# A change to a kernel

A Trainium2 kernel in raw Bass. Each change is traced through the code before it is run; then its result is given, and at the end why.

## The inputs

From the reference program:

~~~python
kernel_name = 'mk_xattn_seq_d4_seqx_r8_eb9bf3'
~~~

The reference program's inputs, by name, type and shape:

~~~text
x: float32 [8, 100, 256]
ctx_1024: float32 [8, 1444, 128]
pos_1xS: int32 [1, 100]
mask_BxS2_bk0: bool [8, 1444]
mask_BxS_ik0: int32 [8, 100]
L0_xattn_ln_q_g: float32 [256]
L0_xattn_ln_q_b: float32 [256]
L0_xattn_Wq: float32 [256, 1024]
L0_xattn_Wkv: float32 [128, 2048]
L0_xattn_Wo: float32 [1024, 256]
L0_xattn_attn_gate: float32 [1]
L0_xattn_ln_ff_g: float32 [256]
L0_xattn_ln_ff_b: float32 [256]
L0_xattn_W1: float32 [256, 1024]
L0_xattn_W2: float32 [1024, 256]
L0_xattn_ff_gate: float32 [1]
L1_xattn_ln_in_w: float32 [256]
L1_xattn_ln_post_attn_w: float32 [256]
L1_xattn_ln_post_cross_w: float32 [256]
L1_xattn_v_qkv: float32 [256, 768]
L1_xattn_l_qkv: float32 [256, 768]
L1_xattn_v_dense: float32 [256, 256]
L1_xattn_l_dense: float32 [256, 256]
L1_xattn_cq_w: float32 [256, 128]
L1_xattn_ckv_w: float32 [128, 256]
L1_xattn_cdense_w: float32 [128, 256]
L1_xattn_v_gate: float32 [256, 688]
L1_xattn_v_up: float32 [256, 688]
L1_xattn_v_down: float32 [688, 256]
L1_xattn_l_gate: float32 [256, 688]
L1_xattn_l_up: float32 [256, 688]
L1_xattn_l_down: float32 [688, 256]
L2_xattn_W_mem: float32 [256, 128]
L2_xattn_W_gate: float32 [256, 512]
L2_xattn_b_gate: float32 [256]
L2_xattn_norm_w: float32 [256]
L3_xattn_W_mem: float32 [256, 128]
L3_xattn_W_gate: float32 [256, 512]
L3_xattn_b_gate: float32 [256]
L3_xattn_norm_w: float32 [256]
~~~

## The kernel

This version passes the check below. Parts that the changes do not touch are left out, as marked.

~~~python
import numpy as np
import concourse.bass as bass
from concourse import mybir
from contextlib import ExitStack
FP32 = mybir.dt.float32
FP32R = mybir.dt.float32r
U8 = mybir.dt.uint8
I32 = mybir.dt.int32
ALU = mybir.AluOpType
ACT = mybir.ActivationFunctionType
AX = mybir.AxisListType
P = 128
B, S, D = 8, 100, 256
T = B * S
HALF = T // 2
C = D // P
SK, DM = 1444, 128
# ... lines 18 to 25 left out
CHUNKS = 12
# ... lines 27 to 34 left out
WIDE = dict(groups=[[128] * 4, [128] * 3, [128] * 3, [128, 128, 64]],
            q_pieces=[(0, 3), (3, 6), (6, 8), (8, 11), (11, 14), (14, 16)],
            tiles=[[c] for c in range(CHUNKS)], ring=3, item_slots=8, c_slot=3, rb_slot=8)
NARROW = dict(groups=[[S]], q_pieces=[(0, 1)],
              tiles=[[0, 1, 2, 3], [4, 5, 6, 7], [8, 9], [10, 11]], ring=2, item_slots=3, c_slot=1, rb_slot=3)
ATTS = [dict(WIDE, kind=0, c_pieces=2), dict(WIDE, kind=1, c_pieces=1),
# ... lines 41 to 44 left out
def batch_counts(a):
    nu = sum(len(g) for g in a["groups"])
    ng, nt, nq = len(a["groups"]), len(a["tiles"]), len(a["q_pieces"])
    return dict(raw_t=16, raw_n=32, raw_m=16 if a["kind"] == 0 else 0, q_in=16,
                t_hi=1, n_hi=1, t_lo=1, n_lo=1, bias=1 if a["kind"] == 0 else 0,
                qbd=1 if a["kind"] == 1 else 0, q_mm=nq, q_hi=nq, q_lo=nq,
# ... lines 51 to 53 left out
COUNTS = [batch_counts(a) for a in ATTS]
STARTED_BY = dict(sync=["raw_t", "raw_n", "raw_m", "q_in"],
                  vector=["t_hi", "n_hi", "bias", "q_lo", "s_neg", "nmax", "rden", "pt_lo", "o_ev"],
                  gpsimd=["t_lo", "n_lo", "qbd", "diag"],
                  scalar=["q_hi", "p_exp", "pt_hi", "rb_sb", "c_ev"],
                  tensor=["q_mm", "s_mm", "t_mm", "pv_mm", "rb_mm", "c_mm"])
def build_layers(nc, ins, out):
    ctx = ExitStack()
    with ctx:
# ... lines 63 to 68 left out
        wide = sb("wide", [P, 7, SK])
# ... lines 70 to 74 left out
        nhi = sb("nhi", [P, 2, CHUNKS, DM], FP32R)
        nlo = sb("nlo", [P, 2, CHUNKS, DM], FP32R)
# ... lines 77 to 87 left out
        vm = sb("vm", [P, T])
        cossin = sb("cossin", [P, 2, S])
        late = sb("late", [P, SK // 4])
        tgate = sb("tgate", [P, 2])
        negmin3 = sb("negmin3", [P, 7, 3])
        negmax = sb("negmax", [P, 7])
        den = sb("den", [P, 7])
        rdn = sb("rdn", [P, 7])
        ps = ctx.enter_context(nc.psum_tensor("ps", [P, 8, 512], FP32))
        mask_u8 = late[:, :].bitcast(U8)
        rot = late[:, 0:P]
        causal = late[0:S, P:P + S]
        raw = work[:, 0:1536]
        outT = work[:, 1536:3136]
        bias = work[:, 3136:6024].rearrange("p (j k) -> p j k", j=2)
# ... lines 103 to 108 stand in the diff
        rstd = work[:, 7936:8736]
        vtok = work[0:S, 6336:8384].rearrange("p (b d) -> p b d", b=B)
        wflat = wide[:, :, :].rearrange("p u k -> p (u k)")
        wq = wflat[:, 0:2048].rearrange("p (c n) -> p c n", c=C)
        wo = wflat[:, 0:2048].rearrange("p (c n) -> p c n", c=8)
        w1 = wflat[:, 2048:4096].rearrange("p (c n) -> p c n", c=C)
        w2 = wflat[:, 4096:6144].rearrange("p (c n) -> p c n", c=8)
        wqkv = wflat[:, 6144:9216].rearrange("p (e c n) -> p e c n", e=2, c=C)
        wcq = wflat[:, 9216:9472].rearrange("p (c n) -> p c n", c=C)
        wdn1 = wflat[:, 0:1024].rearrange("p (e c n) -> p e c n", e=2, c=C)
        kbd = wflat[:, 1024:4224].rearrange("p (j h q) -> p j h q", j=2, h=HEADS)
        sself = wflat[0:S, 4224:5824].rearrange("p (h q) -> p h q", h=HEADS)
        wgu = wflat[:, 0:5504].rearrange("p (g e c n) -> p g e c n", g=2, e=2, c=C)
        wdown = wflat[:, 5504:8576].rearrange("p (e c n) -> p e c n", e=2, c=FC1)
        gsilu = wflat[:, 8576:9376].rearrange("p (j t) -> p j t", j=2)
# ... lines 124 to 138 left out
        ctok = big[0:S, 7 * T + 512:7 * T + 768]
        cq = big[:, 0:T]
        cT = big[:, T:2 * T]
        qbd1 = big[:, 4 * T:6 * T]
        hexp = big[:, 0:12 * HALF].rearrange("p (e c t) -> p e c t", e=2, c=FC1)
        mc = big[:, 0:2 * T].rearrange("p (c t) -> p c t", c=C)
        gate = big[:, 2 * T:4 * T].rearrange("p (c t) -> p c t", c=C)
        ctxT = xn
        rotated = work[:, 4736:5536].rearrange("p (j t) -> p j t", j=2)
        postab = rbc[0:S, 0, 0:2 * P]
        pos_i = rbc[:, 0, 256:356].bitcast(I32)
        pos_f = rbc[:, 1, 100:200]
        pos_neg = rbc[:, 1, 200:300]
        onehot = rbc[0:S, 1, 0:S]
        tt_i = big[:, 0:T].bitcast(I32)
# ... lines 154 to 159 stand in the diff
        passed = {n: sem(f"passed_{n}") for n in ("loads", "scores")}
        load_consts = sem("load_consts")
        load_x = sem("load_x")
        load_w0 = sem("load_w0")
        load_wo = sem("load_wo")
        load_w12 = sem("load_w12")
        load_qkv = sem("load_qkv")
        load_w1att = sem("load_w1att")
        load_d1 = sem("load_d1")
        load_rot = sem("load_rot")
        load_cd = sem("load_cd")
        load_gu = sem("load_gu")
        load_down = sem("load_down")
        load_w23 = sem("load_w23")
        consts = sem("consts")
# ... lines 175 to 180 left out
        norm_ok = sem("norm_ok")
        gates_ok = sem("gates_ok")
        DENSE = ["q0", "o0", "f1", "f2", "qk", "rt", "vt", "d1", "cq", "cd", "gu", "dn", "g2", "g3"]
        mm = {n: sem(f"{n}_mm") for n in DENSE}
        ev = {n: sem(f"{n}_ev") for n in DENSE}
# ... lines 186 to 215 left out
        base = [{n: LEAD + B * sum(COUNTS[m][n] for m in range(l)) for n in A} for l in range(5)]
# ... lines 217 to 221 left out
        def wait(eng, l, name, i, j, k=0):
            eng.wait_ge(A[name], at(l, name, i, j, k))
        def carry_wait(eng, name):
            eng.sem_inc(passed[name], 1)
        def next_batch(i, j):
            return i, j + 1
        def plan(a, k, nxt):
            groups = a["groups"]
            last = k == len(groups) - 1
            ng = 0 if last else k + 1
            items = [("s", ng, u, j) for u in range(len(groups[ng])) for j in range(3)] if nxt or not last else []
            q_items = [("q", x) for x in range(len(a["q_pieces"]))] if nxt else []
            if last and len(groups) == 1:
                items = q_items + items
            elif k == len(groups) - 2:
# ... lines 237 to 239 left out
        def unit_index(a, g, u):
            return sum(len(x) for x in a["groups"][:g]) + u
        def unit_col(a, g, u):
            return sum(sum(x) for x in a["groups"][:g]) + sum(a["groups"][g][:u])
        def slot_of(a, g, u, j):
            odd = (g if len(a["groups"]) > 1 else j) % 2
# ... lines 246 to 250 left out
            return next(x + 1 for x in range(len(a["q_pieces"])) if q_cols(a, x)[1] >= min(col, q_cols(a, len(a["q_pieces"]) - 1)[1]))
        def s_cols(a):
            return P if a["kind"] < 2 else S
        block = ctx.enter_context(nc.Block())
        @block.sync
        def _(sp):
            for n in STARTED_BY["sync"]:
                sp.sem_inc(A[n], LEAD)
            sp.dma_start(x[:, :, :], ins["xT"]).then_inc(load_x, 16)
            for dst, src in [(vec[:, :], ins["vec"]), (ident[:, :], ins["ident"]),
                             (hmask8[:, :], ins["hmask8"]), (hmask16[:, :], ins["hmask16"]),
                             (tgate[:, :], ins["gates"].partition_broadcast(P)),
                             (postab, ins["postab"]), (pos_i, ins["pos"].partition_broadcast(P)),
                             (tt_i, ins["tt"].partition_broadcast(P))]:
                sp.dma_start(dst, src).then_inc(load_consts, 16)
# ... lines 266 to 280 stand in the diff
                            wait(sp, l, "q_mm", i, j - 1, 0)
                        carry_wait(sp, "loads")
                        if l == 0:
                            sp.dma_start(qb[:, j, :].rearrange("p (c t) -> p c t", c=8),
                                         big8[:, :, bass.ds(b * S, S)]).then_inc(A["q_in"], 16)
                        elif l == 1:
                            sp.dma_start(qb[:, j, 0:S], cq[:, bass.ds(b * S, S)]).then_inc(A["q_in"], 16)
                        else:
                            sp.dma_start(qb[:, j, 0:2 * S].rearrange("p (c t) -> p c t", c=C),
                                         x[:, :, bass.ds(b * S, S)]).then_inc(A["q_in"], 16)
                        if l == 0:
                            wait(sp, l, "bias", i, j - 1, 1)
# ... lines 293 to 308 stand in the diff
            sp.dma_start(w2, ins["w2"]).then_inc(load_w12, 16)
            for e in range(2):
                sp.dma_start(wqkv[:, e, :, :], ins["qkv"][e]).then_inc(load_qkv, 16)
            sp.dma_start(wcq, ins["wcq"]).then_inc(load_qkv, 16)
            sp.wait_ge(A["bias"], done(0, "bias"))
            sp.dma_start(rot, ins["rot"]).then_inc(load_rot, 16)
            sp.dma_start(causal, ins["causal"]).then_inc(load_rot, 16)
            sp.wait_ge(A["c_mm"], done(0, "c_mm"))
            sp.dma_start(wck, ins["wck"]).then_inc(load_w1att, 16)
            sp.dma_start(wcv, ins["wcv"]).then_inc(load_w1att, 16)
            sp.wait_ge(mm["o0"], 4)
            for e in range(2):
                sp.dma_start(wdn1[:, e, :, :], ins["dense1"][e]).then_inc(load_d1, 16)
            sp.wait_ge(rope, 16)
            sp.wait_ge(ev["vt"], 8)
            with sp.Fori(0, B // 2) as i:
                for j in range(2):
                    b = sp.snap(i * 2 + j)
                    sp.wait_ge(sa_ctt, i * 2 + (LEAD + j - 1))
                    carry_wait(sp, "loads")
# ... lines 329 to 336 stand in the diff
                for e in range(2):
                    sp.dma_start(wgu[:, g, e, :, :], ins["gu"][g, e]).then_inc(load_gu, 16)
            for e in range(2):
                sp.dma_start(wdown[:, e, 0:FC1 - 1, :], ins["down"][e, 0:(FC1 - 1) * P, :]
                             .rearrange("(c p) n -> p c n", p=P)).then_inc(load_down, 16)
                sp.dma_start(wdown[0:FF1 % P, e, FC1 - 1, :], ins["down"][e, (FC1 - 1) * P:FF1, :])\
                  .then_inc(load_down, 16)
            for l in (2, 3):
                if l == 2:
                    sp.wait_ge(mm["cd"], 4)
                else:
                    sp.wait_ge(mm["g2"], 4)
# ... lines 349 to 359 stand in the diff
        @block.tensor
        def _(pe):
            for n in STARTED_BY["tensor"]:
                pe.sem_inc(A[n], LEAD)
            pe.sem_inc(sa_ctt, LEAD)
            def bank(t, m):
                return ps[:, 4 * t + m % 4, 0:HALF]
            def half(ap, t):
                return ap[:, t * HALF:(t + 1) * HALF]
            def norm(n, centre):
                if centre:
                    for t in range(2):
                        if n == 0:
                            pe.wait_ge(load_x, 16)
                            pe.wait_ge(consts, 1)
                        else:
                            pe.wait_ge(ev["o0"], 2 * t + 2)
# ... lines 377 to 384 left out
            def dense(name, tiles, operands, ready):
                for t in range(2):
                    ready(t)
                    for m in range(tiles):
                        if m >= 4:
                            pe.wait_ge(ev[name], t * tiles + m - 3)
# ... lines 391 to 395 left out
            def attention(l):
                a = ATTS[l]
                groups, tiles, ring = a["groups"], a["tiles"], a["ring"]
                nu = sum(len(g) for g in groups)
                nq, nt, ngr = len(a["q_pieces"]), len(tiles), len(groups)
                def q_piece(i, j, xq):
# ... lines 402 to 409 left out
                    elif xq == 0:
# ... lines 411 to 419 left out
                    elif l == 1:
# ... lines 421 to 425 left out
                    last.then_inc(A["q_mm"], 1)
                def s_piece(i, j, g, u, jj):
# ... lines 428 to 433 left out
                    if n == 0:
                        wait(pe, l, "t_lo", i, j, 1)
# ... lines 436 to 447 left out
                def t_tile(i, j, k, c):
                    tt = k * nt + c
                    if c == 0:
                        wait(pe, l, "p_exp", i, j, unit_index(a, k, len(groups[k]) - 1) + 1)
# ... lines 452 to 454 left out
                    for ch in tiles[c]:
                        kr, ks = chunk_rows(ch), chunk_start(ch)
                        for u, rows in enumerate(groups[k]):
                            src = wide[0:rows, slot_of(a, k, u, j), ks:ks + kr]
# ... lines 459 to 461 left out
                def pv_tile(i, j, k, c):
                    p = j % 2
                    tt = k * nt + c
                    if c == 0:
                        wait(pe, l, "n_lo", i, j, 1)
                        wait(pe, l, "o_ev", i, j, k)
                    wait(pe, l, "pt_lo", i, j, tt + 1)
                    w = sum(groups[k])
                    for n, ch in enumerate(tiles[c]):
                        kr = chunk_rows(ch)
                        for r, (lh, rh) in enumerate([(nhi, pthi), (nhi, ptlo), (nlo, pthi)]):
                            last = pe.matmul(ps[:, 6, 0:w], lh[0:kr, p, ch, :],
                                             rh[0:kr, tt % ring, n * w:(n + 1) * w],
                                             start=ch == 0 and r == 0, stop=ch == CHUNKS - 1 and r == 2)
                    last.then_inc(A["pv_mm"], 1)
                def rb(i, j, k):
                    wait(pe, l, "diag", i, j, unit_index(a, k, len(groups[k]) - 1) + 1)
# ... lines 479 to 483 left out
                    for u, rows in enumerate(groups[k]):
# ... lines 485 to 488 left out
                def c_piece(i, j, xq):
                    if xq == 0:
                        wait(pe, l, "o_ev", i, j, ngr)
                        wait(pe, l, "rb_sb", i, j, ngr)
# ... lines 493 to 500 left out
                    elif l == 1:
# ... lines 502 to 514 left out
                def step(i, j, k, nxt, before=None):
                    last = k == ngr - 1
                    items = plan(a, k, nxt)
                    for s in range(nt + 2):
                        if s < nt:
                            t_tile(i, j, k, s)
                        for at_slot, it in items:
                            if at_slot == s:
                                item(*(next_batch(i, j) if last or it[0] == "q" else (i, j)), it)
                        if s >= 2:
                            pv_tile(i, j, k, s - 2)
                        if before is not None and s - a["c_slot"] in range(a["c_pieces"]):
                            c_piece(*before, s - a["c_slot"])
                        if s == a["rb_slot"]:
                            rb(i, j, k)
                for xq in range(nq):
                    q_piece(0, 0, xq)
                for u in range(len(groups[0])):
                    for jj in range(3):
                        s_piece(0, 0, 0, u, jj)
                step(0, 0, 0, True)
                with pe.Fori(0, B // 2 - 1) as i:
                    for j in range(2):
                        for k in range(1, ngr):
                            step(i, j, k, True)
                        step(i, j + 1, 0, True, before=(i, j))
                for j in range(2):
                    for k in range(1, ngr):
                        step(B // 2 - 1, j, k, j == 0)
                    if j == 0:
                        step(B // 2 - 1, 1, 0, False, before=(B // 2 - 1, 0))
                for xq in range(a["c_pieces"]):
                    c_piece(B // 2 - 1, 1, xq)
# ... lines 548 to 552 left out
            def ready(t):
                pe.wait_ge(norm_ok, 2 * t + 2)
                if t == 0:
                    pe.wait_ge(load_w0, 48)
                    pe.wait_ge(cossin_ok, 1)
            dense("q0", 8, lambda t, m: [(wq[:, c, m * P:(m + 1) * P], half(xn[:, c, :], t)) for c in range(C)], ready)
            pe.wait_ge(ev["q0"], 16)
            attention(0)
            def ready(t):
                pe.wait_ge(A["c_ev"], done(0, "c_ev"))
                pe.wait_ge(load_wo, 16)
            dense("o0", 2, lambda t, m: [(wo[:, c, m * P:(m + 1) * P], half(big8[:, c, :], t)) for c in range(8)], ready)
            norm(1, True)
            def ready(t):
                pe.wait_ge(norm_ok, 4 + 2 * t + 2)
                pe.wait_ge(load_w12, 32)
            dense("f1", 8, lambda t, m: [(w1[:, c, m * P:(m + 1) * P], half(xn[:, c, :], t)) for c in range(C)], ready)
            def ready(t):
                pe.wait_ge(ev["f1"], 8 * t + 8)
            dense("f2", 2, lambda t, m: [(w2[:, c, m * P:(m + 1) * P], half(big8[:, c, :], t)) for c in range(8)], ready)
# ... lines 573 to 575 left out
            def ready(t):
                pe.wait_ge(xe_l, t + 1)
                pe.wait_ge(load_qkv, 48)
            dense("qk", 4, lambda t, m: experts(wqkv, t, m), ready)
            for b in range(B):
                if b % 4 == 0:
                    pe.wait_ge(ev["qk"], 4 * (b // 4) + 4)
# ... lines 583 to 587 left out
            def ready(t):
                pe.wait_ge(ev["vt"], 4 * t + 4)
                pe.wait_ge(load_rot, 32)
            dense("rt", 4, lambda t, m: [(rot, half(qk[:, m, :], t))], ready)
# ... lines 592 to 620 left out
            with pe.Fori(0, B // 2 - 1) as i:
# ... lines 622 to 624 left out
            sa_scores(B // 2 - 1, 1)
            sa_rest(B // 2 - 1, 0)
            sa_rest(B // 2 - 1, 1)
            def ready(t):
                pe.wait_ge(xe_l, 2 + t + 1)
                pe.wait_ge(load_d1, 32)
            dense("d1", 2, lambda t, m: experts(wdn1, t, m), ready)
            norm(3, False)
            def ready(t):
                pe.wait_ge(norm_ok, 12 + 2 * t + 2)
            dense("cq", 1, lambda t, m: [(wcq[:, c, :], half(xn[:, c, :], t)) for c in range(C)], ready)
            pe.wait_ge(ev["cq"], 2)
# ... lines 637 to 639 left out
            def ready(t):
                pe.wait_ge(A["c_ev"], done(1, "c_ev"))
                pe.wait_ge(load_cd, 16)
            dense("cd", 2, lambda t, m: [(wcd[:, m * P:(m + 1) * P], half(cT, t))], ready)
            norm(4, False)
            for t in range(2):
# ... lines 646 to 661 left out
                pe.wait_ge(ev["gu"], t * FC1 + FC1)
                for m in range(C):
# ... lines 664 to 668 left out
                    last.then_inc(mm["dn"], 1)
            for l in (2, 3):
                name = f"g{l}"
                pe.wait_ge(load_w23, 48 * (l - 1))
                if l == 2:
                    pe.wait_ge(ev["dn"], 4)
                else:
                    pe.wait_ge(norm_ok, 24)
                attention(l)
                def ready(t):
                    pe.wait_ge(A["c_ev"], done(l, "c_ev"))
                dense(name, 2, lambda t, m: [(wgate[:, n, m * P:(m + 1) * P], half((x if n < 2 else mc)[:, n % 2, :], t))
                                             for n in range(4)], ready)
                norm(l + 3, False)
        @block.scalar
        def _(act):
# ... lines 685 to 707 left out
            def x_ready(n, t):
                if n == 2:
                    act.wait_ge(ev["f2"], 2 * t + 2)
                elif n == 3:
                    act.wait_ge(ev["d1"], 2 * t + 2)
                elif n == 4:
                    act.wait_ge(ev["cd"], 2 * t + 2)
                else:
                    act.wait_ge(fuse, 4 * (n - 5) + 2 * t + 2)
            def attention(l):
                a = ATTS[l]
                groups, tiles, ring = a["groups"], a["tiles"], a["ring"]
                nt, ngr = len(tiles), len(groups)
                scale = 1.0 if l < 2 else D ** -0.5
                def q_hi(i, j, xq):
                    wait(act, l, "q_mm", i, j, xq + 1)
# ... lines 724 to 726 left out
                def p_exp(i, j, g, u):
# ... lines 728 to 730 left out
                    act.activation(wide[0:m, s, :], wide[0:m, s, :], ACT.Exp, bias=negmax[0:m, s:s + 1], scale=-1.0,
                                   accum_out=den[0:m, s:s + 1]).then_inc(A["p_exp"], 1)
                def pt_hi(i, j, k, c):
                    tt = k * nt + c
                    kr = chunk_rows(tiles[c][0])
                    w = sum(groups[k]) * len(tiles[c])
# ... lines 737 to 740 left out
                def rb_out(i, j, k):
                    g_par = (k if ngr > 1 else j) % 2
                    w = sum(groups[k])
# ... lines 744 to 746 left out
                def c_out(i, j, xq):
# ... lines 748 to 751 left out
                    elif l == 1:
# ... lines 753 to 757 left out
                def step(i, j, k, nxt, before=None):
                    last = k == ngr - 1
                    items = plan(a, k, nxt)
                    bi = next_batch(i, j) if last else (i, j)
                    for s in range(nt + 2):
                        if s < nt:
                            pt_hi(i, j, k, s)
                        for at_slot, it in items:
                            if at_slot == s and it[0] == "q":
                                q_hi(*next_batch(i, j), it[1])
                        for at_slot, it in items:
                            if at_slot == s - 1 and it[0] == "s" and it[3] == 2:
                                p_exp(*bi, it[1], it[2])
                        if before is not None and s - a["c_slot"] in range(a["c_pieces"]):
                            c_out(*before, s - a["c_slot"])
                        if s == a["rb_slot"] + 1:
                            rb_out(i, j, k)
                for xq in range(len(a["q_pieces"])):
                    q_hi(0, 0, xq)
                for u in range(len(groups[0])):
                    p_exp(0, 0, 0, u)
                step(0, 0, 0, True)
                with act.Fori(0, B // 2 - 1) as i:
                    for j in range(2):
                        for k in range(1, ngr):
                            step(i, j, k, True)
                        step(i, j + 1, 0, True, before=(i, j))
                for j in range(2):
                    for k in range(1, ngr):
                        step(B // 2 - 1, j, k, j == 0)
                    if j == 0:
                        step(B // 2 - 1, 1, 0, False, before=(B // 2 - 1, 0))
                for xq in range(a["c_pieces"]):
                    c_out(B // 2 - 1, 1, xq)
            act.wait_ge(load_consts, 16 * 8)
            act.activation(tgate[:, :], tgate[:, :], ACT.Tanh).then_inc(gates_ok, 1)
            act.wait_ge(consts, 1)
            norm(0, True, eps5)
            act.wait_ge(consts, 2)
            for t in range(2):
                for m in range(8):
                    act.wait_ge(mm["q0"], 8 * t + m + 1)
                    act.activation(big8[:, m, t * HALF:(t + 1) * HALF], bank(t, m), ACT.Copy, scale=DH0 ** -0.5)\
                       .then_inc(ev["q0"], 1)
            attention(0)
            norm(1, True, eps5)
            for t in range(2):
                for m in range(8):
                    act.wait_ge(mm["f1"], 8 * t + m + 1)
                    act.activation(big8[:, m, t * HALF:(t + 1) * HALF], bank(t, m), ACT.Gelu).then_inc(ev["f1"], 1)
            norm(2, False, eps6)
            for t in range(2):
                for m in range(4):
                    act.wait_ge(mm["qk"], 4 * t + m + 1)
                    act.activation(qk[:, m, t * HALF:(t + 1) * HALF], bank(t, m), ACT.Copy).then_inc(ev["qk"], 1)
            for b in range(B):
                act.wait_ge(mm["vt"], b + 1)
                act.activation(vtok[:, b, :], ps[0:S, b, 0:D], ACT.Copy).then_inc(ev["vt"], 1)
# ... lines 816 to 826 left out
            with act.Fori(0, B // 2) as i:
# ... lines 828 to 831 left out
            for t in range(2):
                act.wait_ge(mm["cq"], t + 1)
                act.activation(cq[:, t * HALF:(t + 1) * HALF], bank(t, 0), ACT.Copy, scale=float(np.float32(CHD1 ** -0.5)))\
                   .then_inc(ev["cq"], 1)
# ... lines 836 to 845 left out
            for l in (2, 3):
                attention(l)
                name = f"g{l}"
                for t in range(2):
                    for m in range(C):
                        act.wait_ge(mm[name], 2 * t + m + 1)
                        act.activation(gate[:, m, t * HALF:(t + 1) * HALF], bank(t, m), ACT.Sigmoid,
                                       bias=vcol(f"b{l}", m)).then_inc(ev[name], 1)
                norm(l + 3, False, eps6)
        @block.vector
        def _(dve):
# ... lines 857 to 871 left out
            def norm(n, centre, g, bvec, dst=xn):
# ... lines 873 to 878 left out
                for t in range(2):
# ... lines 880 to 883 left out
                    for c in range(C):
                        d = dst[:, c, t * HALF:(t + 1) * HALF]
                        if bvec is None:
                            dve.tensor_scalar(d, d, vcol(g, c), None, ALU.mult).then_inc(norm_ok, 1)
                        else:
                            dve.tensor_scalar(d, d, vcol(g, c), vcol(bvec, c), ALU.mult, ALU.add).then_inc(norm_ok, 1)
            def residual(name, gcol=None):
                for t in range(2):
                    for m in range(C):
                        dve.wait_ge(mm[name], 2 * t + m + 1)
                        xs = x[:, m, t * HALF:(t + 1) * HALF]
                        if gcol is None:
                            dve.tensor_tensor(xs, bank(t, m), xs, ALU.add).then_inc(ev[name], 1)
                        else:
                            dve.scalar_tensor_tensor(xs, bank(t, m), tgate[:, gcol:gcol + 1], xs, ALU.mult, ALU.add)\
                               .then_inc(ev[name], 1)
            def expert_tokens(n, src, src_ready):
                for t in range(2):
                    src_ready(t)
                    dve.tensor_tensor(tok(xe[:, 0, :, :], t), tok(src, t), both(vm[:, t * HALF:(t + 1) * HALF]), ALU.mult)\
                       .then_inc(xe_v, 1)
            def attention(l):
                a = ATTS[l]
                groups, tiles, ring = a["groups"], a["tiles"], a["ring"]
                nu = sum(len(g) for g in groups)
                nt, ngr = len(tiles), len(groups)
                scale = 1.0 if l < 2 else D ** -0.5
                def t_hi(i, j):
                    wait(dve, l, "s_mm", i, j - 1, 0)
                    wait(dve, l, "raw_t", i, j, 16)
                    dve.tensor_copy(thi[:, j % 2, :], raw[:, 0:SK]).then_inc(A["t_hi"], 1)
# ... lines 915 to 921 stand in the diff
                        dve.tensor_scalar(bias[:, j % 2, :], mask_u8, BIG, -BIG, ALU.mult, ALU.add)\
                           .then_inc(A["bias"], 1)
                def q_lo(i, j, xq):
                    c0, c1 = q_cols(a, xq)
                    wait(dve, l, "q_hi", i, j, xq + 1)
                    dve.scalar_tensor_tensor(qlo[:, j % 2, c0:c1], ps[:, xq % 3, 0:c1 - c0], scale,
                                             qhi[:, j % 2, c0:c1].bitcast(FP32), ALU.mult, ALU.subtract)\
                       .then_inc(A["q_lo"], 1)
                def s_neg(i, j, g, u, jj):
                    n = 3 * unit_index(a, g, u) + jj
                    s = slot_of(a, g, u, j)
                    m = s_cols(a)
                    k0, k1 = PIECES[jj]
                    if n == 0 and l > 0 and isinstance(i, int) and i == 0:
# ... lines 936 to 942 left out
                    dve.tensor_tensor_reduce(out=wide[0:m, s, k0:k1], in0=ps[0:m, jj, 0:k1 - k0],
# ... lines 944 to 956 left out
                def pt_lo(i, j, k, c):
                    tt = k * nt + c
                    kr = chunk_rows(tiles[c][0])
                    w = sum(groups[k]) * len(tiles[c])
                    wait(dve, l, "pt_hi", i, j, tt + 1)
                    dve.tensor_tensor(ptlo[0:kr, tt % ring, 0:w], ps[0:kr, 3 + tt % ring, 0:w],
                                      pthi[0:kr, tt % ring, 0:w].bitcast(FP32), ALU.subtract).then_inc(A["pt_lo"], 1)
                def o_ev(i, j, k):
                    g_par = (k if ngr > 1 else j) % 2
                    w = sum(groups[k])
                    c0 = unit_col(a, k, 0)
                    if k == 0:
                        wait(dve, l, "c_mm", i, j, 0)
                    wait(dve, l, "rb_sb", i, j, k + 1)
# ... lines 971 to 977 stand in the diff
                    nb = next_batch(i, j)
                    for s in range(nt + 2):
                        for at_slot, it in items:
                            if at_slot == s:
                                if it[0] == "q":
                                    q_lo(*nb, it[1])
                                else:
                                    s_neg(*bi, *it[1:])
                                    if it[3] == 2:
                                        nmax(*bi, it[1], it[2])
                        if s < nt:
                            pt_lo(i, j, k, s)
                        for at_slot, it in items:
                            if at_slot == s - 2 and it[0] == "s" and it[3] == 2:
                                rden(*bi, it[1], it[2])
                        if nxt and ngr > 1:
                            if k == 0 and s == 3:
                                t_hi(*nb)
                            if k == 1 and s == 3:
# ... lines 997 to 1014 stand in the diff
                for u in range(len(groups[0])):
                    for jj in range(3):
                        s_neg(0, 0, 0, u, jj)
                    nmax(0, 0, 0, u)
                n_hi(0, 0)
                for u in range(len(groups[0])):
                    rden(0, 0, 0, u)
# ... lines 1022 to 1037 stand in the diff
            attention(0)
            dve.wait_ge(gates_ok, 1)
            residual("o0", 0)
            norm(1, True, "ln_ff_g", "ln_ff_b")
            residual("f2", 1)
            norm(2, False, "ln_in", None)
            expert_tokens(0, xn, lambda t: dve.wait_ge(norm_ok, 8 + 2 * t + 2))
            for t in range(2):
                for m in range(4):
                    n = 4 * t + m
                    q4 = qk[:, m, t * HALF:(t + 1) * HALF].rearrange("p (b s) -> p b s", s=S)
                    r4 = rotated[:, n % 2, :].rearrange("p (b s) -> p b s", s=S)
                    cos4 = cossin[:, 0, :].unsqueeze(1).to_broadcast([P, 4, S])
                    sin4 = cossin[:, 1, :].unsqueeze(1).to_broadcast([P, 4, S])
                    dve.wait_ge(mm["rt"], n + 1)
# ... lines 1053 to 1088 left out
            with dve.Fori(0, B // 2) as i:
# ... lines 1090 to 1098 left out
            expert_tokens(2, xn, lambda t: dve.wait_ge(norm_ok, 16 + 2 * t + 2))
            for t in range(2):
                for m in range(FC1):
# ... lines 1102 to 1105 left out
                    if n >= 1:
                        dve.wait_ge(ev["gu"], n)
                    dve.tensor_tensor(hgu[0:rows, :], ps[0:rows, 4 * t + (2 * m + 1) % 4, 0:HALF],
                                      gsilu[0:rows, m % 2, :], ALU.mult).then_inc(gu_h, 1)
                for m in range(C):
                    dve.wait_ge(mm["dn"], 2 * t + m + 1)
                    xs = x[:, m, t * HALF:(t + 1) * HALF]
                    dve.tensor_tensor(xs, bank(t, m), xs, ALU.add).then_inc(ev["dn"], 1)
            for l in (2, 3):
                attention(l)
                name = f"g{l}"
                for t in range(2):
                    for m in range(C):
                        dve.wait_ge(ev[name], 2 * t + m + 1)
# ... lines 1120 to 1127 left out
        def _(pool):
# ... lines 1129 to 1133 left out
            pool.memset(raw, 0.0)
# ... lines 1135 to 1137 left out
            pool.memset(ones[:, :], 1.0).then_inc(consts, 1)
# ... lines 1139 to 1150 left out
            pool.tensor_tensor(vm[:, :].rearrange("p (b s) -> p b s", b=B)[:, :, 0:S - 1],
                               tt_one[:, :, 0:S - 1], tt_one[:, :, 1:S], ALU.mult).then_inc(consts, 1)
            def tok(ap, t):
                return ap[:, :, t * HALF:(t + 1) * HALF]
            def expert_tokens(n, src):
                for t in range(2):
                    pool.wait_ge(xe_v, 2 * n + t + 1)
                    pool.tensor_tensor(tok(xe[:, 1, :, :], t), tok(src, t), tok(xe[:, 0, :, :], t), ALU.subtract)\
                        .then_inc(xe_l, 1)
            def attention(l):
                a = ATTS[l]
                groups = a["groups"]
                ngr = len(groups)
                def t_lo(i, j):
                    wait(pool, l, "t_hi", i, j, 1)
                    pool.tensor_tensor(tlo[:, j % 2, :], raw[:, 0:SK], thi[:, j % 2, :].bitcast(FP32), ALU.subtract)\
# ... lines 1167 to 1173 stand in the diff
                        wait(pool, l, "q_mm", i, j, 0)
                        wait(pool, l, "q_in", i, j, 16)
                        pool.tensor_tensor(qbd1.rearrange("p (h q) -> p h q", h=HEADS),
                                           qb[:, j % 2, 0:S].unsqueeze(1).to_broadcast([P, HEADS, S]),
                                           hmask16[:, :].unsqueeze(2).to_broadcast([P, HEADS, S]), ALU.mult)\
                            .then_inc(A["qbd"], 1)
                def make_diag(i, j, g, u):
                    s = slot_of(a, g, u, j)
                    m = s_cols(a)
                    if u == 0:
                        wait(pool, l, "rb_mm", i, j, g)
# ... lines 1185 to 1210 stand in the diff
            attention(0)
            expert_tokens(0, xn)
            def make_kbd(i, j):
                pool.wait_ge(sa_in[j], i * 32 + 32)
                for c in range(C):
                    ins_ = pool.tensor_tensor(kbd[:, j, 8 * c:8 * c + 8, :],
                                              qkb[:, j, 2 + c, :].unsqueeze(1).to_broadcast([P, 8, S]),
                                              hmask8[:, :].unsqueeze(2).to_broadcast([P, 8, S]), ALU.mult)
                ins_.then_inc(sa_kbd, 1)
            with pool.Fori(0, B // 2) as i:
                for j in range(2):
                    make_kbd(i, j)
            expert_tokens(1, ctxT)
            pool.wait_ge(load_w1att, 32)
            pool.memset(watt[:, 0:2048], 0.0).then_inc(wcv_step, 1)
# ... lines 1226 to 1228 left out
            pool.wait_ge(ev["cq"], 2)
# ... lines 1230 to 1232 left out
            for t in range(2):
                if t == 1:
                    pool.wait_ge(mm["dn"], 2)
                for m in range(FC1):
# ... lines 1237 to 1242 left out
                    pool.tensor_tensor(hexp[0:rows, 1, m, :], hgu[0:rows, :], hexp[0:rows, 0, m, :],
                                       ALU.subtract).then_inc(ev["gu"], 1)
            for l in (2, 3):
                if l == 2:
                    pool.wait_ge(mm["gu"], 4 * FC1)
                else:
                    pool.wait_ge(norm_ok, 24)
# ... lines 1250 to 1269 left out
def kernel(**inputs):
# ... lines 1271 to 1305 left out
    return y.transpose(2, 1, 0).reshape(B, S, D)
~~~

## The check

Each version is built for the chip and then run in the instruction-level simulator with its race detector on. The run must end, and the outputs must be finite and agree with the reference within bounds. A version can fail by a data race, a semaphore race, a deadlock, NaN or inf, wrong values, a read of memory that it has not written, or a refusal by the build. The simulator fills memory that was never written with NaN and refuses most reads of bytes that still belong to an earlier tile.

## Change 1, to the kernel above

~~~diff
--- before.py
+++ after.py
@@ -103,6 +103,7 @@
         rbc = work[:, 6024:7048].rearrange("p (j k) -> p j k", j=2)
         diag = work[:, 7048:7560].rearrange("p (j k) -> p j k", j=4)
         qb = work[:, 7560:9160].rearrange("p (j k) -> p j k", j=2)
+        raw_narrow = wide[:, 5:7, :].rearrange("p u k -> p (u k)")[:, 0:1536]
         xe = work[:, 1536:4736].rearrange("p (e c t) -> p e c t", e=2, c=C)
         xn = work[:, 4736:6336].rearrange("p (c t) -> p c t", c=C)
         xc = work[:, 6336:7936].rearrange("p (c t) -> p c t", c=C)
@@ -154,6 +155,8 @@
         tt_one = big[:, T:2 * T].rearrange("p (b s) -> p b s", b=B)
         VEC = {n: k for k, n in enumerate(
             ["ln_q_g", "ln_q_b", "ln_ff_g", "ln_ff_b", "ln_in", "ln_cross", "ln_post", "n2", "n3", "b2", "b3"])}
+        def raw_ctx(l):
+            return raw if len(ATTS[l]["groups"]) > 1 else raw_narrow
         def vcol(name, c):
             return vec[:, 2 * VEC[name] + c:2 * VEC[name] + c + 1]
         A = {n: sem(n) for names in STARTED_BY.values() for n in names}
@@ -266,15 +269,16 @@
             sp.dma_start(wq, ins["wq"]).then_inc(load_w0, 16)
             sp.dma_start(wk0, ins["wk0"]).then_inc(load_w0, 16)
             sp.dma_start(wv0, ins["wv0"]).then_inc(load_w0, 16)
-            def attention_loads(l):
-                a = ATTS[l]
+            def attention_loads(l, ready):
+                narrow = len(ATTS[l]["groups"]) == 1
                 with sp.Fori(0, B // 2) as i:
                     for j in range(2):
                         b = sp.snap(i * 2 + j)
-                        wait(sp, l, "n_lo", i, j - 1, 1)
+                        wait(sp, l, "t_lo" if narrow else "n_lo", i, j - 1, 1)
                         carry_wait(sp, "loads")
                         sp.dma_start(raw[:, 0:SK], ins["ctxT"][bass.ds(b, 1), :, :].rearrange("o p k -> p (o k)"))\
                           .then_inc(A["raw_t"], 16)
+                        ready()
                         if l == 1:
                             wait(sp, l, "qbd", i, j - 1, 0)
                         else:
@@ -293,16 +297,19 @@
                             carry_wait(sp, "loads")
                             sp.dma_start(mask_u8, ins["mask"][bass.ds(b, 1), :].rearrange("o k -> (o k)")
                                          .partition_broadcast(P)).then_inc(A["raw_m"], 16)
-                        wait(sp, l, "t_lo", i, j, 1)
+                        if narrow:
+                            wait(sp, l, "n_lo", i, j - 1, 1)
+                        else:
+                            wait(sp, l, "t_lo", i, j, 1)
                         carry_wait(sp, "loads")
                         ctx_b = ins["ctx"][bass.ds(b, 1), :, :]
-                        rawn = raw.rearrange("p (c d) -> p c d", c=CHUNKS)
+                        rawn = raw_ctx(l).rearrange("p (c d) -> p c d", c=CHUNKS)
                         sp.dma_start(rawn[:, 0:FULL, :], ctx_b[:, 0:FULL * P, :]
                                      .rearrange("o (c p) d -> p (o c) d", p=P)).then_inc(A["raw_n"], 16)
                         sp.dma_start(rawn[0:TAIL, FULL:CHUNKS, :], ctx_b[:, FULL * P:SK, :]
                                      .rearrange("o (c p) d -> p (o c) d", p=TAIL)).then_inc(A["raw_n"], 16)
-            sp.wait_ge(ev["q0"], 16)
-            attention_loads(0)
+            sp.wait_ge(consts, 1)
+            attention_loads(0, lambda: sp.wait_ge(ev["q0"], 16))
             sp.wait_ge(A["t_mm"], done(0, "t_mm"))
             sp.dma_start(wo, ins["wo"]).then_inc(load_wo, 16)
             sp.dma_start(w1, ins["w1"]).then_inc(load_w12, 16)
@@ -329,8 +336,7 @@
                     sp.dma_start(qkb[:, j, :, :], qk[:, :, bass.ds(b * S, S)]).then_inc(sa_in[j], 16)
                     sp.dma_start(vb[:, j, :], vtok[:, bass.ds(b, 1), :].rearrange("p o d -> p (o d)"))\
                       .then_inc(sa_in[j], 16)
-            sp.wait_ge(ev["cq"], 2)
-            attention_loads(1)
+            attention_loads(1, lambda: sp.wait_ge(ev["cq"], 2))
             sp.wait_ge(A["t_mm"], done(1, "t_mm"))
             sp.dma_start(wcd, ins["wcd"]).then_inc(load_cd, 16)
             for g in range(2):
@@ -349,11 +355,7 @@
                 sp.dma_start(wmem, ins["wmem"][l - 2]).then_inc(load_w23, 16)
                 sp.dma_start(wmemT, ins["wmemT"][l - 2]).then_inc(load_w23, 16)
                 sp.dma_start(wgate, ins["wgate"][l - 2]).then_inc(load_w23, 16)
-                if l == 2:
-                    sp.wait_ge(ev["dn"], 4)
-                else:
-                    sp.wait_ge(norm_ok, 24)
-                attention_loads(l)
+                attention_loads(l, (lambda: sp.wait_ge(ev["dn"], 4)) if l == 2 else (lambda: sp.wait_ge(norm_ok, 24)))
             sp.wait_ge(norm_ok, 28)
             sp.dma_start(out, x[:, :, :]).then_inc(stored, 16)
             sp.wait_ge(stored, 16)
@@ -915,7 +917,7 @@
                 def n_hi(i, j):
                     wait(dve, l, "pv_mm", i, j - 1, 0)
                     wait(dve, l, "raw_n", i, j, 32)
-                    dve.tensor_copy(nhi[:, j % 2, :, :], raw.rearrange("p (c d) -> p c d", c=CHUNKS)).then_inc(A["n_hi"], 1)
+                    dve.tensor_copy(nhi[:, j % 2, :, :], raw_ctx(l).rearrange("p (c d) -> p c d", c=CHUNKS)).then_inc(A["n_hi"], 1)
                 def make_bias(i, j):
                     if l == 0:
                         wait(dve, l, "raw_m", i, j, 16)
@@ -971,7 +973,7 @@
                     wait(dve, l, "pv_mm", i, j, (k + 1) * nt)
                     dve.tensor_tensor(outT[:, c0:c0 + w], ps[:, 6, 0:w], rbc[:, g_par, 0:w], ALU.mult)\
                        .then_inc(A["o_ev"], 1)
-                def step(i, j, k, nxt):
+                def step(i, j, k, nxt, after_next=False):
                     last = k == ngr - 1
                     items = plan(a, k, nxt)
                     bi = next_batch(i, j) if last else (i, j)
@@ -997,18 +999,18 @@
                                 n_hi(*nb)
                             if k == 1 and s == 6:
                                 make_bias(*nb)
+                        if ngr == 1:
+                            if s == 1 and nxt:
+                                n_hi(*nb)
+                            if s == 3 and after_next:
+                                t_hi(i, j + 2)
                     for at_slot, it in items:
                         if at_slot > nt - 1 and it[0] == "s" and it[3] == 2:
                             rden(*bi, it[1], it[2])
                     o_ev(i, j, k)
-                def step_narrow(i, j, nxt):
-                    nb = next_batch(i, j)
-                    if nxt:
-                        t_hi(*nb)
-                    step(i, j, 0, nxt)
-                    if nxt:
-                        n_hi(*nb)
                 t_hi(0, 0)
+                if ngr == 1:
+                    t_hi(0, 1)
                 make_bias(0, 0)
                 for xq in range(len(a["q_pieces"])):
                     q_lo(0, 0, xq)
@@ -1022,16 +1024,10 @@
                 with dve.Fori(0, B // 2 - 1) as i:
                     for j in range(2):
                         for k in range(ngr):
-                            if ngr > 1:
-                                step(i, j, k, True)
-                            else:
-                                step_narrow(i, j, True)
+                            step(i, j, k, True, True)
                 for j in range(2):
                     for k in range(ngr):
-                        if ngr > 1:
-                            step(B // 2 - 1, j, k, j == 0)
-                        else:
-                            step_narrow(B // 2 - 1, j, j == 0)
+                        step(B // 2 - 1, j, k, j == 0)
             dve.wait_ge(cossin_mm, 1)
             dve.tensor_copy(cossin[:, :, :], ps[:, 7, 0:2 * S].rearrange("p (n s) -> p n s", n=2)).then_inc(cossin_ok, 1)
             norm(0, True, "ln_q_g", "ln_q_b")
@@ -1167,7 +1163,7 @@
                         .then_inc(A["t_lo"], 1)
                 def n_lo(i, j):
                     wait(pool, l, "n_hi", i, j, 1)
-                    pool.tensor_tensor(nlo[:, j % 2, :, :], raw.rearrange("p (c d) -> p c d", c=CHUNKS),
+                    pool.tensor_tensor(nlo[:, j % 2, :, :], raw_ctx(l).rearrange("p (c d) -> p c d", c=CHUNKS),
                                        nhi[:, j % 2, :, :].bitcast(FP32), ALU.subtract).then_inc(A["n_lo"], 1)
                 def make_qbd(i, j):
                     if l == 1:
@@ -1185,26 +1181,32 @@
                     wait(pool, l, "rden", i, j, unit_index(a, g, u) + 1)
                     pool.tensor_tensor(diag[0:m, u, 0:m], ident[0:m, 0:m], rdn[0:m, s:s + 1].to_broadcast([m, m]),
                                        ALU.mult).then_inc(A["diag"], 1)
-                def step(i, j, k, nxt):
+                def step(i, j, k, nxt, after_next=False):
                     last = k == ngr - 1
-                    if nxt and k == 0:
+                    if nxt and k == 0 and ngr > 1:
                         t_lo(*next_batch(i, j))
+                    if nxt and ngr == 1:
+                        n_lo(*next_batch(i, j))
                     if nxt and k == 1:
                         make_qbd(*next_batch(i, j))
                     for _, it in plan(a, k, nxt):
                         if it[0] == "s" and it[3] == 2:
                             make_diag(*(next_batch(i, j) if last else (i, j)), it[1], it[2])
-                    if nxt and k == min(1, ngr - 1):
+                    if nxt and k == 1:
                         n_lo(*next_batch(i, j))
+                    if after_next and ngr == 1:
+                        t_lo(i, j + 2)
                 make_qbd(0, 0)
                 t_lo(0, 0)
+                if ngr == 1:
+                    t_lo(0, 1)
                 n_lo(0, 0)
                 for u in range(len(groups[0])):
                     make_diag(0, 0, 0, u)
                 with pool.Fori(0, B // 2 - 1) as i:
                     for j in range(2):
                         for k in range(ngr):
-                            step(i, j, k, True)
+                            step(i, j, k, True, True)
                 for j in range(2):
                     for k in range(ngr):
                         step(B // 2 - 1, j, k, j == 0)
~~~

### Trace

1. Hunks in order.
- New `raw_narrow`: 1536 fp32 columns from the start of `wide` slots 5 and 6.
- `raw_ctx(l)` gives `raw` for layers with several groups and `raw_narrow` otherwise.
- Sync `attention_loads`: narrow layers gate the `raw_t` load on the previous `t_lo`; `ready()` sits after the `raw_t` DMA.
- The `raw_n` load waits on the previous `n_lo` for narrow layers and writes `raw_ctx(l)`. Layer 0 starts on `consts >= 1`, and `ev["q0"]` moves into `ready`.
- Layer 1: `ev["cq"]` moves into `ready`.
- Layers 2 and 3: `ev["dn"]` and `norm_ok` move into `ready`.
- DVE `n_hi` reads `raw_ctx(l)`.
- DVE `step` gains `after_next`; narrow `n_hi(nb)` at s=1, `t_hi(i, j+2)` at s=3, prologue `t_hi(0, 1)`; `step_narrow` is removed.
- Pool `n_lo` reads `raw_ctx(l)`; narrow `n_lo(next)` first, `t_lo(i, j+2)` last, prologue `t_lo(0, 1)`.

2. Shape and placement. Two slots hold 2×1444 = 2888 columns, so 1536 = 12×128 fits. It lies on wide-flat columns 7220 to 8756. The operand is fp32 SBUF, legal for sync DMA, DVE and Pool. No allocation is added.

3. Never-written bytes in `raw_narrow`? `n_hi` reads all 128 partitions of 12 chunks. The DMAs fill `rawn[:, 0:FULL]` and `rawn[0:TAIL, FULL:CHUNKS]`, and `pool.memset(raw, 0.0)` covers only `raw`. The untouched rows hold older contents of `wide`: first `wqkv` (6144 to 9216, all partitions), later, among others, `gsilu` (from 8576). These bytes were written and are ordinary values. `pv_tile` reads only `lh[0:kr, ...]`, so they never reach the result.

4. Does the first `raw_n` write of layer 2 race with the old readers of those columns? On the sync queue it follows `ready()` of batch 0, which is `wait_ge(ev["dn"], 4)`. DVE raises `ev["dn"]` after `mm["dn"]`, so the matmuls reading `wdown` are complete. The DVE reads of `gsilu` produce `hgu`, which feeds `ev["gu"]`, which the PE waits on before `dn`. That closes layer 2. For layer 3, `wait n_lo (i, j-1, 1)` at batch 0 is the total of layer 2's `n_lo`, and Pool's `n_lo` follows `n_hi`.

5. Do narrow score slots touch 5 or 6? `slot_of` starts from `odd = (g if ... else j) % 2` with unit 0; the rest of it is left out.

6. The early `raw_t` load of layer 0. `consts >= 1` is raised by Pool's `memset(ones)`, after `memset(raw)` on the same queue. The Trainium skill (GPSIMD Engine Reference) says each Q7 core runs its share in order and an instruction completes when all eight cores have finished, so `raw` is zeroed. The passing code gated the norm on this same value, and `raw` is `work[:, 0:1536]`, disjoint from `xe`, `xn`, `xc` and `rstd`. `q_in` reads `big8` after `ready()`, as before.

7. Layer 1. The first load waits `n_lo(0, -1, 1)`, which is layer 0's total, so the last reader of `raw` is done. `cq` is read after `ev["cq"] >= 2`. The sync queue has already issued the self-attention loads by then. Early `raw_n(0)` waits on `t_lo(0)`, which Pool issues after `ev["cq"]`.

8. Layers 2 and 3, `raw_t(0)`. It waits `t_lo(0, -1, 1)`, the previous layer's `t_lo` total. For l=2, `raw` was last read by layer 1's `n_hi` and `n_lo`. Is that ordered? `sp.wait_ge(mm["cd"], 4)` precedes it; `cd` follows `c_ev` done(1), which follows every `pv_tile`, and those wait on `n_lo`. For l=3 only `t_hi` and `t_lo` read `raw`, and the `t_lo` wait covers both.

9. Counts per narrow layer. `t_hi` has batches 0 and 1 in the prologue, then the loop over batches 0 to 5 gives 2 to 7; the tail has `after_next=False`. That is 8. `n_hi` has batch 0, then 1 to 6 in the loop and 7 in the tail, 8. Pool matches. With nt=4, s runs 0 to 5, so s=1 and s=3 occur.

10. Prologue deadlock? The sync order is `raw_t(0)`, ready, `q_in(0)`, `raw_n(0)`, wait `t_lo(0)`, `raw_t(1)`, wait `q_mm(…, 0, 0)`, `q_in(1)`, wait `n_lo(0)`, `raw_n(1)`, wait `t_lo(1)`. DVE `t_hi(0, 1)` waits `s_mm(0, 0, 0)`, meaning scores before batch 0, and `raw_t(1)`. That load needs `t_lo(0)`, which needs only `t_hi(0)` and Pool's `ev["gu"]`-era or `norm_ok` waits. `ready` for l=2 needs `ev["dn"]`, raised by DVE before `attention`; for l=3, `norm_ok` 24 likewise. Pool runs `t_lo(0)`, `t_lo(1)`, `n_lo(0)`. `n_hi(0)` comes after `s_neg(0)`, which needs PE scores on `t_lo(0)` and `q_in(0)`. There is no cycle.

11. Steady state at batch n. The PE prologue does `step(0)`, which holds q and s of batch n+1. DVE `n_hi(n+1)` at s=1 waits `pv_mm(n, 0)`, meaning pv of batch n−1 is done; that batch last read `nhi` slot (n+1)%2. It also waits `raw_n(n+1)`, which needs `n_lo(n)`, issued in Pool step n−1, and `q_mm` before n, already past. `t_hi(n+2)` at s=3 waits `s_mm(n+1, 0)`, meaning scores of batch n are done; those were the readers of `thi` slot n%2 and were issued in PE step n−1. `raw_t(n+2)` needs `t_lo(n+1)` from Pool step n−1, and it sits behind `raw_n(n+1)`. `q_in(n+1)` is issued before both. Pool's `t_lo(n+1)` follows `diag(n)`, whose `rden(n)` comes in DVE step n−1. At n=5, `t_hi(7)` is the last; batch 6 issues `n_hi(7)`. All waits point backwards.

12. Other readers of `thi` or `nhi`? `tlo` slot n%2 is written after `t_hi(n+2)`, so after those scores. `nlo` is written after `n_hi`, so after the pv wait. The matmul lines of `s_piece`, `q_piece` and `c_piece` are left out.

13. Semaphore ambiguity. `raw_t(b)` is issued only after `t_lo(b−1)`, and `raw_n(b)` only after `n_lo(b−1)`, so one batch is in flight per semaphore. The narrow `raw_n` wait keeps its `carry_wait`. The repeated `ready()` inside `Fori` waits on a constant that is already met. `q_in(b)` still follows the `q_mm` wait, and `q_in(b−1)` was consumed: `raw_n(b−1)`'s predecessor `n_lo` and `t_lo(b−1)` no longer prove this directly. `q_mm(b−1, 0)` only shows q of b−2 is done, so `q_in(b−1)` and `q_in(b)` can be in flight together. At b=1, `q_in(1)` follows only `t_lo(0)`, whereas before it followed `n_lo(0)`, hence `s_neg(0)`, hence `q_mm(0)`. A consumer waiting `q_in` ≥ base+16 can then be met by either DMA. The Trainium skill (DMA: Bandwidth & Descriptors) warns that two DMAs in flight on one semaphore can fill the count before the first has landed.

14. Checking step 13. The printed wait is `wait(sp, l, "q_mm", i, j - 1, 0)`; at j=1, i=0 this is the count before batch 0, already met. `t_lo(0)` depends on `t_hi(0)`, `raw_t(0)` and earlier layers, and none of these on `q_in(0)`. The PE's `q_in` wait lies in left-out `q_piece` lines; Pool's printed form is `wait(..., "q_in", i, j, 16)`. Nothing orders `q_in(1)`'s increment after that wait in layer 2.

15. Forecast. The data hazards in steps 4, 8 and 11 close on printed waits, and no deadlock appears. The fault met first is in layer 2: `q_in(0)` and `q_in(1)` share one semaphore unordered, so the wait for 16 can be met by different increments. A resulting stale read of `qb` is secondary. A semaphore race is expected.

Verdict before the run: it fails with a semaphore race (chance of passing: 22 in 100).

### Result

The version failed with a semaphore race.

~~~text
SemaphoreRace: SP (I-364) increments semaphore 103:q_in from 1296 to 1312 and is not ordered after PE (I-7201)'s wait for it >= 1296, which can be met by SP (I-333) (incremented it to 1296) and also by this update: on hardware the wait may pass after either.
~~~

## Trying a fix

Steps 13 and 14 found this: I-364 is `q_in(1)`, taking 103:q_in from 1296 to 1312, and I-7201 is the PE wait that I-333, `q_in(0)`, should meet. For narrow layers, the sync queue must wait on `q_mm` of batch b−1 itself; that count follows PE's wait.

~~~diff
--- before.py
+++ after.py
@@ -283,5 +283,5 @@
                             wait(sp, l, "qbd", i, j - 1, 0)
                         else:
-                            wait(sp, l, "q_mm", i, j - 1, 0)
+                            wait(sp, l, "q_mm", i, j - 1, 1 if narrow else 0)
                         carry_wait(sp, "loads")
                         if l == 0:
~~~

A narrow layer has one query piece, so k=1 counts exactly batch b−1, and at batch 0 it equals the previous layer's total. PE raises that count in step b−2, before it needs `q_in(b)`, and `raw_t(b)` is already issued, so no cycle appears. The `carry_wait` after it remains. Wide layers keep their order through `n_lo`. The remaining risk is a second fault in left-out readers of the moved buffers or slots; it seems smaller than the chance of a pass. Chance of passing: 82 in 100.

The patched version passed the check.

The run confirms that waiting for `q_mm` of batch b−1 removes the reported race and leaves no other fault the check sees; the patched version was not run on a chip. The fault is cured. It gives up only issuing `q_in(b)`, and the loads queued behind it, before those q matmuls finish; the early `raw_t` load and `raw_narrow` stay. The order rests on PE's wait in left-out `q_piece` lines. The message names no layer, and the definition of `LEAD` is left out, so that I-364 is `q_in(1)` of layer 2 is inferred from the count. The sentence before the run that wide layers keep their order through `n_lo` is not shown for layer 0, whose `q_piece` lines and part of `plan` are left out; the patch leaves the wide waits as they were.

## Why change 1 failed

An increment must be ordered after a wait that it could also meet, or after the increments which that wait counted. The Trainium skill's page "DMA: Bandwidth & Descriptors" gives the hardware reason: a later DMA's early completions can fill the count while the first is landing, so on a chip `qb` could be read stale. Before the change, `wait(sp, l, "n_lo", i, j - 1, 1)` at the head of each trip supplied the order.

The trace in hindsight. Steps 13 and 14 decided it: they traced the order that the old `n_lo` wait had supplied and named the two `q_in` loads as unordered.

The result settles step 14's open point: PE does wait on `q_in` in left-out lines. Step 5 rested on the left-out part of `slot_of`, step 12 on matmul operands, and steps 10 and 11 on the left-out parts of `plan` and on `at`. The patched version passes the check, so those places raise no fault in the simulator; that settles nothing about the chip.

To carry over. When a load loop's gating wait is swapped for an earlier signal to prefetch further, recheck each other DMA semaphore in that loop: the next increment must still follow the consumer's wait for the previous one, or the increments which that wait counted, and the old wait may have supplied that order indirectly.
